# Layer-norm of upcoming chunks split into two halves and moved to an earlier step of the main loop

A Trainium2 kernel in Tile, reviewed for correctness before it was run.

## The reference

~~~python
import numpy as np
import jax
import jax.numpy as jnp
def _softmax(x, axis=-1):
    return jax.nn.softmax(x, axis=axis)
def _gelu(x):
    return jax.nn.gelu(x, approximate=True)
def _silu(x):
    return jax.nn.silu(x)
def _sigmoid(x):
    return jax.nn.sigmoid(x)
def _layernorm(x, axis=-1, eps=1e-05):
    m = jnp.mean(x, axis=axis, keepdims=True)
    v = jnp.var(x, axis=axis, keepdims=True)
    return (x - m) / jnp.sqrt(v + eps)
def _scatter_add(tgt, idx, src, axis=0):
    return tgt.at[idx].add(src)
def _segment_sum(src, seg, n):
    return jax.ops.segment_sum(src, seg, n)
kernel_name = 'mk_flamingo_gated_d1_seqx_r2_f318de'
def setup_inputs(seed: int=0):
    np.random.seed(seed)
    _w = jnp.asarray
    def _rec_inputs():
        import jax
        import jax.numpy as jnp
        _rk = jax.random.key(seed)
        x = -0.000125 + 0.9999 * jax.random.normal(jax.random.fold_in(_rk, 1), (8, 512, 2048), jnp.float32)
        _lenS = 512 - jax.random.randint(jax.random.fold_in(_rk, 7), (8,), 0, max(1, 512 // 4) + 1, jnp.int32)
        _lenS2 = 512 - jax.random.randint(jax.random.fold_in(_rk, 8), (8,), 0, max(1, 512 // 4) + 1, jnp.int32)
        _ctx_4096P = jax.random.normal(jax.random.fold_in(_rk, 11), (8, 16, 2048), jnp.float32)
        _ctx_4096c = jax.random.dirichlet(jax.random.fold_in(_rk, 511), 0.3 * jnp.ones((16,), jnp.float32), (8, 512))
        _ctx_4096t = jnp.einsum('bsk,bkd->bsd', _ctx_4096c, _ctx_4096P)
        _ctx_4096t = _ctx_4096t * jax.lax.rsqrt(jnp.mean(jnp.square(_ctx_4096t)) + 1e-12) * 0.953939
        ctx_4096 = -1.52775e-05 + 0.999936 * (_ctx_4096t + 0.3 * jax.random.normal(jax.random.fold_in(_rk, 611), (8, 512, 2048), jnp.float32))
        _validS = jnp.arange(512)[None, :] < _lenS[:, None]
        _validS2 = jnp.arange(512)[None, :] < _lenS2[:, None]
        _causal = jnp.tril(jnp.ones((512, 512), dtype=bool))
        mask_Bx1x4096_ff1 = jnp.where(jnp.ones((8, 1, 2048), dtype=bool), 1.0, 0.0).astype(jnp.float32)
        _g = jax.random.normal(jax.random.fold_in(_rk, 9001), (2, 1), jnp.float32)
        _g = jnp.sign(_g) * jnp.maximum(jnp.abs(_g), 1.0) + (_g == 0) * 1.0
        g_xattn = _g[0]
        g_ffn = _g[1]
        return (x, ctx_4096, mask_Bx1x4096_ff1, g_xattn, g_ffn)
    x, ctx_4096, mask_Bx1x4096_ff1, g_xattn, g_ffn = _rec_inputs()
    def _L0_xattn_setup():
        import jax, jax.numpy as jnp
        import numpy as np
        W = 128
        H = 8
        D = 512
        DK = D // 2
        def _to_patches(x):
            b, d, s = x.shape
            np_ = s // W
            return x.reshape(b, d, np_, W).transpose(0, 2, 1, 3).reshape(b * np_, d, W)
        key = jax.random.key(seed)
        ks = jax.random.split(key, 10)
        B, S = (8, 2048)
        qk = jax.random.normal(ks[0], (B, D, S), dtype=jnp.float32)
        v = jax.random.normal(ks[1], (B, D, S), dtype=jnp.float32)
        masks = jnp.ones((B, 1, S), dtype=jnp.float32)
        sc = 1.0 / np.sqrt(D)
        Wq = jax.random.normal(ks[2], (DK, D), dtype=jnp.float32) * sc
        bq = jnp.zeros((DK,), dtype=jnp.float32)
        Wk = jax.random.normal(ks[3], (DK, D), dtype=jnp.float32) * sc
        bk = jnp.zeros((DK,), dtype=jnp.float32)
        Wv = jax.random.normal(ks[4], (DK, D), dtype=jnp.float32) * sc
        bv = jnp.zeros((DK,), dtype=jnp.float32)
        Wo = jax.random.normal(ks[5], (D, DK), dtype=jnp.float32) * (1.0 / np.sqrt(DK))
        bo = jnp.zeros((D,), dtype=jnp.float32)
        return dict(qk=qk, v=v, masks=masks, Wq=Wq, bq=bq, Wk=Wk, bk=bk, Wv=Wv, bv=bv, Wo=Wo, bo=bo)
    _L0_xattn_all = _L0_xattn_setup()
    _L0_xattn_in = {k: v for k, v in _L0_xattn_all.items() if k in ('Wq', 'bq', 'Wk', 'bk', 'Wv', 'bv', 'Wo', 'bo')}
    del _L0_xattn_all
    def _L0_ffn_setup():
        import jax, jax.numpy as jnp
        import numpy as np
        K_TOP = 8
        key = jax.random.key(seed)
        k1, k2, k3 = jax.random.split(key, 3)
        B, S, H, E = (4, 2048, 2048, 64)
        hidden_states = jax.random.normal(k1, (B, S, H), dtype=jnp.float32)
        router_weight = jax.random.normal(k2, (E, H), dtype=jnp.float32)
        router_bias = jnp.zeros((E,), dtype=jnp.float32)
        expert_bias = jax.random.normal(k3, (E, H), dtype=jnp.float32) * 0.1
        return {'hidden_states': hidden_states, 'router_weight': router_weight, 'router_bias': router_bias, 'expert_bias': expert_bias}
    _L0_ffn_all = _L0_ffn_setup()
    _L0_ffn_in = {k: v for k, v in _L0_ffn_all.items() if k in ('router_weight', 'router_bias', 'expert_bias')}
    del _L0_ffn_all
    return {'x': x, 'ctx_4096': ctx_4096, 'mask_Bx1x4096_ff1': mask_Bx1x4096_ff1, 'g_xattn': g_xattn, 'g_ffn': g_ffn, 'L0_xattn_Wq': _L0_xattn_in['Wq'], 'L0_xattn_bq': _L0_xattn_in['bq'], 'L0_xattn_Wk': _L0_xattn_in['Wk'], 'L0_xattn_bk': _L0_xattn_in['bk'], 'L0_xattn_Wv': _L0_xattn_in['Wv'], 'L0_xattn_bv': _L0_xattn_in['bv'], 'L0_xattn_Wo': _L0_xattn_in['Wo'], 'L0_xattn_bo': _L0_xattn_in['bo'], 'L0_ffn_router_weight': _L0_ffn_in['router_weight'], 'L0_ffn_router_bias': _L0_ffn_in['router_bias'], 'L0_ffn_expert_bias': _L0_ffn_in['expert_bias']}
def reference(x, ctx_4096, mask_Bx1x4096_ff1, g_xattn, g_ffn, L0_xattn_Wq, L0_xattn_bq, L0_xattn_Wk, L0_xattn_bk, L0_xattn_Wv, L0_xattn_bv, L0_xattn_Wo, L0_xattn_bo, L0_ffn_router_weight, L0_ffn_router_bias, L0_ffn_expert_bias):
    import jax
    import jax.numpy as jnp
    def _L0_xattn_ref(qk, v, masks, Wq, bq, Wk, bk, Wv, bv, Wo, bo):
        import jax, jax.numpy as jnp
        import numpy as np
        W = 128
        H = 8
        D = 512
        DK = D // 2
        def _to_patches(x):
            b, d, s = x.shape
            np_ = s // W
            return x.reshape(b, d, np_, W).transpose(0, 2, 1, 3).reshape(b * np_, d, W)
        B, _, S = qk.shape
        np_ = S // W
        qp = _to_patches(qk)
        vp = _to_patches(v)
        mp = _to_patches(masks)
        q = jnp.einsum('ed,bdw->bew', Wq, qp) + bq[:, None]
        k = jnp.einsum('ed,bdw->bew', Wk, qp) + bk[:, None]
        val = jnp.einsum('ed,bdw->bew', Wv, vp) + bv[:, None]
        BN = q.shape[0]
        dh = DK // H
        qh = q.reshape(BN, H, dh, W)
        kh = k.reshape(BN, H, dh, W)
        vh = val.reshape(BN, H, dh, W)
        scores = jnp.einsum('bhdi,bhdj->bhij', qh, kh) / jnp.sqrt(jnp.asarray(dh, qh.dtype))
        scores = jnp.where(mp[:, :, None, :] > 0, scores, jnp.asarray(-1000000000.0, scores.dtype))
        attn = jax.nn.softmax(scores, axis=-1)
        o = jnp.einsum('bhij,bhdj->bhdi', attn, vh).reshape(BN, DK, W)
        o = jax.nn.gelu(o, approximate=False)
        out = jnp.einsum('de,bew->bdw', Wo, o) + bo[:, None]
        out = out.reshape(B, np_, D, W).transpose(0, 2, 1, 3).reshape(B, D, S)
        out = out * masks
        return out
    def _L0_ffn_ref(hidden_states, router_weight, router_bias, expert_bias):
        import jax, jax.numpy as jnp
        import numpy as np
        K_TOP = 8
        B, S, H = hidden_states.shape
        E = router_weight.shape[0]
        T = B * S
        flat = hidden_states.reshape(T, H)
        logits = jnp.einsum('th,eh->te', flat, router_weight) + router_bias
        scores = jax.nn.softmax(logits, axis=-1)
        topk_w, topk_idx = jax.lax.top_k(scores, K_TOP)
        w_sum = topk_w.sum(axis=-1, keepdims=True)
        w_dense = jnp.zeros((T, E), dtype=scores.dtype).at[jnp.arange(T)[:, None], topk_idx].add(topk_w)
        bias_mix = jnp.einsum('te,eh->th', w_dense, expert_bias)
        out = flat * w_sum + bias_mix
        return out.reshape(B, S, H)
    x = x + jnp.tanh(g_xattn[0]) * _L0_xattn_ref(_layernorm(x, axis=-1), ctx_4096, mask_Bx1x4096_ff1, L0_xattn_Wq, L0_xattn_bq, L0_xattn_Wk, L0_xattn_bk, L0_xattn_Wv, L0_xattn_bv, L0_xattn_Wo, L0_xattn_bo)
    x = x + jnp.tanh(g_ffn[0]) * _L0_ffn_ref(_layernorm(x, axis=-1), L0_ffn_router_weight, L0_ffn_router_bias, L0_ffn_expert_bias)
    return x
_drawn_inputs = setup_inputs
def setup_inputs(seed=0):
    import zlib
    import numpy as np
    out = dict(_drawn_inputs(seed))
    spreads = {'L0_xattn_bq': (0.0, 0.342),
     'L0_xattn_bk': (0.0, 0.8),
     'L0_xattn_bv': (0.0, 0.1),
     'L0_xattn_bo': (0.0, 0.1),
     'L0_ffn_router_bias': (0.0, 0.8)}
    factors = {}
    for name, (base, spread) in spreads.items():
        noise = np.random.default_rng([zlib.crc32(name.encode()), seed]).standard_normal(out[name].shape)
        drawn = base * np.exp(spread * noise) if base else spread * noise
        out[name] = jnp.asarray(drawn.astype(out[name].dtype))
    for name, factor in factors.items():
        out[name] = (out[name] * factor).astype(out[name].dtype)
    return out
~~~

## The kernel before

This version passed the check below.

~~~python
import math
from contextlib import ExitStack
import concourse.bass as bass
import concourse.tile as tile
from concourse import mybir
from concourse.masks import make_identity
from concourse._compat import with_exitstack
F32 = mybir.dt.float32
BF16 = mybir.dt.bfloat16
AF = mybir.ActivationFunctionType
ALU = mybir.AluOpType
AX = mybir.AxisListType
PSUM = bass.MemoryType.PSUM
P = 128
EPS = 1e-5
NEG = -1e9
def bf16_terms(value, n):
    import ml_dtypes
    terms = []
    for _ in range(n):
        t = float(ml_dtypes.bfloat16(value))
        terms.append(t)
        value -= t
    assert value == 0.0
    return terms
@with_exitstack
def flamingo_gated_kernel(
    ctx: ExitStack,
    tc: tile.TileContext,
    x: bass.AP,
    c: bass.AP,
    masks: bass.AP,
    g_xattn: bass.AP,
    g_ffn: bass.AP,
    wqT: bass.AP,
    bq: bass.AP,
    wkT: bass.AP,
    bk: bass.AP,
    wvT: bass.AP,
    bv: bass.AP,
    woT: bass.AP,
    bo: bass.AP,
    rwT: bass.AP,
    rb: bass.AP,
    eb: bass.AP,
    out: bass.AP,
):
    nc = tc.nc
    B, D, S = x.shape
    DK = wqT.shape[1]
    E = eb.shape[0]
    H = 8
    DH = DK // H
    W = P
    NM = D // P
    NE = DK // P
    HR = P // DH
    CW = 512
    NCH = S // CW
    NPP = 2
    HW = NPP * W
    NH = CW // HW
    NK = S // P
    KC = CW // P
    NC = B * NCH
    NG = NC * NH
    SPB = NCH * NH
    SW = 512
    scale = 1.0 / math.sqrt(DH)
    const = ctx.enter_context(tc.tile_pool(name="const", bufs=1))
    work = ctx.enter_context(tc.tile_pool(name="work", bufs=2))
    small = ctx.enter_context(tc.tile_pool(name="small", bufs=2))
    ps_sc = ctx.enter_context(tc.tile_pool(name="ps_sc", bufs=1, space=PSUM))
    ps_tr = ctx.enter_context(tc.tile_pool(name="ps_tr", bufs=2, space=PSUM))
    ps_mm = ctx.enter_context(tc.tile_pool(name="ps_mm", bufs=2, space=PSUM))
    ctx.enter_context(tc.manual_schedule())
    def columns(ch):
        return slice((ch % NCH) * CW, (ch % NCH + 1) * CW)
    def rows_of(t, b, cs):
        return t[b, :, cs].rearrange("(m p) s -> p m s", p=P)
    raw, xn, cxs, mks, xr = {}, {}, {}, {}, {}
    def load_raw(b, i):
        m, j = i // (S // SW), i % (S // SW)
        t = work.tile([P, SW], F32, tag="raw", name=f"raw_{b}_{i}")
        nc.sync.dma_start(t, x[b, m * P : (m + 1) * P, j * SW : (j + 1) * SW])
        raw[b, i] = t
    def load_xn(ch):
        t = work.tile([P, NM, CW], F32, tag="xn", name=f"xn_{ch}")
        nc.sync.dma_start(t, rows_of(x, ch // NCH, columns(ch)))
        xn[ch] = t
    def load_cx(ch, h, queue=nc.sync):
        t = work.tile([P, NM, HW], F32, tag="cx", name=f"cx_{ch}_{h}")
        s0 = (ch % NCH) * CW + h * HW
        queue.dma_start(t, rows_of(c, ch // NCH, slice(s0, s0 + HW)))
        cxs[ch, h] = t
    def load_mask(ch):
        t = work.tile([P, CW], F32, tag="mk", name=f"mk_{ch}", bufs=4)
        nc.sync.dma_start(t, masks[ch // NCH, :, columns(ch)].to_broadcast([P, CW]))
        mks[ch] = t
    def load_xr(ch, queue=nc.sync):
        t = work.tile([P, NM, CW], F32, tag="xr", name=f"xr_{ch}", bufs=6)
        queue.dma_start(t, rows_of(x, ch // NCH, columns(ch)))
        xr[ch] = t
    wv_sb = const.tile([P, NM, DK], F32, name="wv_sb")
    wq_sb = const.tile([P, NM, DK], F32, name="wq_sb")
    wk_sb = const.tile([P, NM, DK], F32, name="wk_sb")
    wo_sb = const.tile([P, NE, D], F32, name="wo_sb")
    rw_sb = const.tile([P, NK, E], F32, name="rw_sb")
    eb_sb = const.tile([2 * E, S], F32, name="eb_sb")
    bv_sb = const.tile([P, DK], F32, name="bv_sb")
    rb_sb = const.tile([P, E], F32, name="rb_sb")
    bq_sb = const.tile([P, NE], F32, name="bq_sb")
    bk_sb = const.tile([P, NE], F32, name="bk_sb")
    bo_sb = const.tile([P, NM], F32, name="bo_sb")
    gates = const.tile([P, 2], F32, name="gates")
    nc.scalar.dma_start(bv_sb, bv.partition_broadcast(P))
    nc.sync.dma_start(wv_sb, wvT.rearrange("(m p) e -> p m e", p=P))
    load_cx(0, 0, nc.scalar)
    load_xr(0)
    load_xr(1, nc.scalar)
    load_cx(0, 1)
    load_xr(2)
    load_xr(3, nc.scalar)
    nc.sync.dma_start(wq_sb, wqT.rearrange("(m p) e -> p m e", p=P))
    nc.scalar.dma_start(wk_sb, wkT.rearrange("(m p) e -> p m e", p=P))
    load_mask(0)
    with nc.allow_non_contiguous_dma(reason="short bias vectors onto partitions"):
        nc.scalar.dma_start(bq_sb, bq.rearrange("(t p) -> p t", p=P))
        nc.scalar.dma_start(bk_sb, bk.rearrange("(t p) -> p t", p=P))
        nc.scalar.dma_start(bo_sb, bo.rearrange("(t p) -> p t", p=P))
    nc.scalar.dma_start(gates[:, 0:1], g_xattn.partition_broadcast(P))
    nc.scalar.dma_start(gates[:, 1:2], g_ffn.partition_broadcast(P))
    nc.scalar.dma_start(rb_sb, rb.partition_broadcast(P))
    def load_later_weights():
        nc.sync.dma_start(wo_sb, woT.rearrange("(t p) d -> p t d", p=P))
        nc.sync.dma_start(rw_sb, rwT.rearrange("(k p) e -> p k e", p=P))
        for i in range(2):
            nc.sync.dma_start(eb_sb[i * E : (i + 1) * E, :], eb)
    ident = const.tile([P, P], F32, name="ident")
    make_identity(nc, ident)
    ident2 = const.tile([P, E], F32, name="ident2")
    for i in range(2):
        nc.vector.tensor_copy(
            ident2[i * E : (i + 1) * E, :], ident[i * E : (i + 1) * E, i * E : (i + 1) * E]
        )
    ones = const.tile([P, P], F32, name="ones")
    nc.vector.memset(ones, 1.0)
    negw = const.tile([P, P], BF16, name="negw")
    nc.vector.memset(negw, 0.0)
    terms = bf16_terms(NEG, 3)
    for r in range(HR):
        for i in reversed(range(3)):
            nc.vector.memset(negw[r * DH : r * DH + i + 1, :], terms[i])
    d1, d2 = slice(0, NM // 2), slice(NM // 2, NM)
    ws = [const.tile([P, NM // 2, DK], F32, name=f"ws{i}") for i in (1, 2, 4)]
    ws1, ws2, ws4 = ws
    w11, w12, w21, w22 = wk_sb[:, d1, :], wk_sb[:, d2, :], wq_sb[:, d1, :], wq_sb[:, d2, :]
    def weight_sums():
        nc.gpsimd.tensor_tensor(ws1, w21, w22, ALU.add)
        nc.gpsimd.tensor_tensor(ws2, ws1, w11, ALU.subtract)
        nc.gpsimd.tensor_tensor(ws4, w12, ws2, ALU.subtract)
    def weight_sums_in_place():
        nc.vector.tensor_tensor(w21, w11, w21, ALU.subtract)
        nc.vector.tensor_scalar(w22, w22, -1.0, None, ALU.mult)
    half = const.tile([P, NM], F32, name="half")
    nc.vector.memset(half, -0.5)
    tgates = const.tile([P, 2], F32, name="tgates")
    rwsum = const.tile([P, E], F32, name="rwsum")
    def prepare():
        nc.scalar.activation(tgates, gates, AF.Tanh)
        nc.vector.tensor_scalar_mul(bo_sb, bo_sb, tgates[:, 0:1])
        nc.gpsimd.tensor_scalar_mul(wo_sb, wo_sb, tgates[:, 0:1])
        nc.gpsimd.tensor_scalar_mul(eb_sb, eb_sb, tgates[:, 1:2])
        pr = ps_tr.tile([P, E], F32, tag="tr", name="pr")
        for k in range(NK):
            nc.tensor.matmul(pr, ones, rw_sb[:, k, :], start=(k == 0), stop=(k == NK - 1))
        nc.scalar.copy(rwsum, pr)
    st1, ln1, st2, lns, nmrs = {}, {}, {}, {}, {}
    def aggregate(st, n, name):
        mv = small.tile([P, NM, 2], F32, tag="mv", name=f"mv{name}", bufs=4)
        for m in range(NM):
            nc.vector.bn_aggr(mv[:, m, :], st[:, m, :n, :])
        v = small.tile([P, NM], F32, tag="var", name=f"v{name}")
        nc.vector.tensor_scalar(v, mv[:, :, 1], EPS, None, ALU.add)
        r = small.tile([P, NM], F32, tag="rstd", name=f"rs{name}", bufs=4)
        nc.gpsimd.tensor_tensor(r, v, half, ALU.pow)
        lns[name] = mv, v, r
    def refine(name):
        mv, v, r = lns.pop(name)
        y = small.tile([P, NM], F32, tag="newton", name=f"y{name}")
        nc.vector.tensor_tensor(y, r, r, ALU.mult)
        nc.vector.tensor_tensor(y, y, v, ALU.mult)
        nc.vector.tensor_scalar(y, y, -0.5, 1.5, ALU.mult, ALU.add)
        nc.vector.tensor_tensor(r, r, y, ALU.mult)
        nmean = small.tile([P, NM], F32, tag="nmean", name=f"nmean{name}", bufs=4)
        nc.vector.tensor_scalar(nmean, mv[:, :, 0], -1.0, None, ALU.mult)
        return nmean, r
    def statistics(b, m, piece, x_):
        if b not in st1:
            st1[b] = small.tile([P, NM, S // 512, 6], F32, tag="st1", name=f"st1_{b}")
        nc.vector.bn_stats(st1[b][:, m, piece, :], x_)
    def stats_x(b, i):
        per = S // SW
        m, j = i // per, i % per
        t = raw.pop((b, i))
        for k in range(SW // 512):
            statistics(b, m, j * (SW // 512) + k, t[:, k * 512 : (k + 1) * 512])
    def norm(ch, engines=None):
        nmean, rs = ln1[ch // NCH]
        if ch // NCH not in nmrs:
            nmr = small.tile([P, NM], F32, tag="nmr", name=f"nmr_{ch}")
            nc.vector.tensor_tensor(nmr, nmean, rs, ALU.mult)
            nmrs[ch // NCH] = nmr
        source = xn.get(ch)
        if source is None:
            source = xr[ch]
            xn[ch] = work.tile([P, NM, CW], F32, tag="xn", name=f"xn_{ch}")
        for m in range(NM):
            e = engines[m] if engines else nc.scalar
            if e is nc.scalar:
                e.activation(
                    xn[ch][:, m, :], source[:, m, :], AF.Identity,
                    bias=nmrs[ch // NCH][:, m : m + 1], scale=rs[:, m : m + 1],
                )
                continue
            e.tensor_scalar(
                xn[ch][:, m, :], source[:, m, :], nmean[:, m : m + 1], rs[:, m : m + 1],
                ALU.add, ALU.mult,
            )
    xts = {}
    c1, c2 = slice(0, CW // 2), slice(CW // 2, CW)
    def sums_of_x(ch, k):
        b11, b12 = xn[ch][:, d1, c1], xn[ch][:, d1, c2]
        b21, b22 = xn[ch][:, d2, c1], xn[ch][:, d2, c2]
        if k == 0:
            xts[ch] = work.tile([P, 3, NM // 2, CW // 2], F32, tag="xt", name=f"xt_{ch}", bufs=1)
        t2, t3, t4 = (xts[ch][:, i, :, :] for i in range(3))
        if k == 0:
            nc.gpsimd.tensor_tensor(t3, b22, b12, ALU.subtract)
        elif k == 1:
            nc.gpsimd.tensor_tensor(t2, t3, b11, ALU.add)
        else:
            nc.gpsimd.tensor_tensor(b12, b12, b11, ALU.subtract)
            nc.gpsimd.tensor_tensor(t4, t2, b21, ALU.subtract)
    qss, kss, vTs, m01s, mnegs = {}, {}, {}, {}, {}
    def mask(ch):
        m01 = work.tile([P, CW], F32, tag="m01", name=f"m01_{ch}", bufs=1)
        nc.vector.tensor_scalar(m01, mks[ch], 0.0, scale, ALU.is_gt, ALU.mult)
        mneg = work.tile([P, CW], BF16, tag="mneg", name=f"mneg_{ch}")
        nc.vector.tensor_scalar(mneg, m01, 0.0, None, ALU.is_equal)
        m01s[ch], mnegs[ch] = m01, mneg
        qss[ch] = work.tile([P, NE, CW], F32, tag="qs", name=f"qs_{ch}")
        kss[ch] = work.tile([P, NE, CW], F32, tag="ks", name=f"ks_{ch}")
    late = []
    def product(shape, name, r=None):
        if late:
            late.append(late.pop(0))
            r = late[0]
        if r is not None:
            return ps_sc.tile(shape, F32, tag=f"sc{r}", name=name)
        return ps_mm.tile(shape, F32, tag="mm", name=name)
    def projected(w_sb, ch, e, name):
        pt = product([P, CW], f"{name}_{ch}_{e}")
        for m in range(NM):
            nc.tensor.matmul(
                pt, w_sb[:, m, e * P : (e + 1) * P], xn[ch][:, m, :],
                start=(m == 0), stop=(m == NM - 1),
            )
        return pt
    def queries(ch, e):
        pq = projected(wq_sb, ch, e, "pq")
        nc.vector.tensor_scalar(qss[ch][:, e, :], pq, bq_sb[:, e : e + 1], None, ALU.add)
    def keys(ch, e):
        pk = projected(wk_sb, ch, e, "pk")
        nc.vector.scalar_tensor_tensor(
            kss[ch][:, e, :], pk, bk_sb[:, e : e + 1], m01s[ch], ALU.add, ALU.mult
        )
    def queries_and_keys(ch, e, between):
        es = slice(e * P, (e + 1) * P)
        x_, t_ = xn[ch], xts[ch]
        q, k = qss[ch][:, e, :], kss[ch][:, e, :]
        bq_, bk_, m01 = bq_sb[:, e : e + 1], bk_sb[:, e : e + 1], m01s[ch]
        s1, s5, u2, u4 = (
            work.tile([P, CW // 2], F32, tag=t, name=f"{t}_{ch}_{e}", bufs=1)
            for t in ("s1", "s5", "u2", "u4")
        )
        banks = [product([P, 2, CW // 2], f"qk_{ch}_{e}_0")]
        def block(i, w_, xb):
            out_ = banks[i // 2][:, i % 2, :]
            for j in range(NM // 2):
                nc.tensor.matmul(
                    out_, w_[:, j, es], xb[:, j, :], start=(j == 0), stop=(j == NM // 2 - 1)
                )
            return out_
        p1 = block(0, w11, x_[:, d1, c1])
        p6 = block(1, ws2, t_[:, 0, :, :])
        nc.vector.tensor_copy(s1, p1)
        nc.vector.tensor_tensor(u2, p6, s1, ALU.add)
        banks.append(product([P, 2, CW // 2], f"qk_{ch}_{e}_1"))
        p2 = block(2, w12, x_[:, d2, c1])
        p5 = block(3, ws1, x_[:, d1, c2])
        nc.vector.scalar_tensor_tensor(k[:, c1], p2, bk_, s1, ALU.add, ALU.add)
        nc.vector.tensor_copy(s5, p5)
        nc.gpsimd.tensor_tensor(u4, u2, s5, ALU.add)
        between(0)
        banks.append(product([P, 2, CW // 2], f"qk_{ch}_{e}_2"))
        p7 = block(4, w21, t_[:, 1, :, :])
        p3 = block(5, ws4, x_[:, d2, c2])
        u3 = work.tile([P, CW // 2], F32, tag="s1", name=f"u3_{ch}_{e}", bufs=1)
        nc.vector.scalar_tensor_tensor(u3, p7, bq_, u2, ALU.add, ALU.add)
        nc.gpsimd.tensor_tensor(q[:, c2], u3, s5, ALU.add)
        nc.vector.scalar_tensor_tensor(k[:, c2], p3, bk_, u4, ALU.add, ALU.add)
        between(1)
        banks.append(product([P, 2, CW // 2], f"qk_{ch}_{e}_3"))
        p4 = block(6, w22, t_[:, 2, :, :])
        nc.vector.tensor_tensor(q[:, c1], p4, u3, ALU.add)
        nc.vector.tensor_tensor(k, k, m01, ALU.mult)
    pvs = {}
    def values(ch, h, i, r=None):
        if i == 0:
            pvs[ch, h] = product([P, NPP, DK], f"pv_{ch}_{h}", r)
        cx, pv = cxs[ch, h], pvs[ch, h]
        for m in range(NM):
            nc.tensor.matmul(
                pv[:, i, :], cx[:, m, i * W : (i + 1) * W], wv_sb[:, m, :],
                start=(m == 0), stop=(m == NM - 1),
            )
    def values_out(ch, h):
        pv = pvs.pop((ch, h))
        del cxs[ch, h]
        vT = work.tile([P, NPP, DK], F32, tag="vT", name=f"vT_{ch}_{h}", bufs=4)
        nc.vector.tensor_tensor(vT, pv, bv_sb[:, None, :].to_broadcast([P, NPP, DK]), ALU.add)
        vTs[ch, h] = vT
    pairs = {}
    def scores(g):
        ch, h = g // NH, g % NH
        sc = [ps_sc.tile([P, NPP, NE, W], F32, tag=f"sc{r}", name=f"sc_{g}_{r}") for r in range(HR)]
        rows = [slice(r * DH, (r + 1) * DH) for r in range(HR)]
        bias = mnegs[ch][:, h * HW : (h + 1) * HW].rearrange("p (a w) -> p a w", w=W)
        for r in range(HR):
            nc.tensor.matmul(
                sc[r], negw[rows[r], :],
                bias[rows[r], :, None, :].to_broadcast([DH, NPP, NE, W]),
                start=True, stop=False,
            )
        for i in range(NPP):
            ws = slice(h * HW + i * W, h * HW + (i + 1) * W)
            for e in range(NE):
                for r in range(HR):
                    nc.tensor.matmul(
                        sc[r][:, i, e, :], qss[ch][rows[r], e, ws], kss[ch][rows[r], e, ws],
                        start=False, stop=(i == NPP - 1 and e == NE - 1),
                    )
        nmx = small.tile([P, HR, NPP, NE], F32, tag="nmx", name=f"nmx_{g}")
        at = [work.tile([P, H, W], F32, tag="at", name=f"at_{g}_{i}", bufs=4) for i in range(NPP)]
        rsum = small.tile([P, NPP, H], F32, tag="rsum", name=f"rsum_{g}")
        pairs[g] = {"sc": sc, "nmx": nmx, "at": at, "rsum": rsum, "atT": {}}
    def maxima(g, rs):
        p = pairs[g]
        for r in rs:
            nc.vector.tensor_reduce(p["nmx"][:, r, :, :], p["sc"][r], AX.X, ALU.max, negate=True)
    def exps(g, q):
        p = pairs[g]
        i = q // 2
        for r in (2 * (q % 2), 2 * (q % 2) + 1):
            for e in range(NE):
                h = e * HR + r
                nc.scalar.activation(
                    p["at"][i][:, h, :], p["sc"][r][:, i, e, :], AF.Exp,
                    bias=p["nmx"][:, r, i, e : e + 1], accum_out=p["rsum"][:, i, h : h + 1],
                )
    def divide(g, i, engine=None):
        p = pairs[g]
        rs = p["rsum"][:, i, :]
        nc.vector.reciprocal(rs, rs)
        (engine or nc.gpsimd).tensor_tensor(
            p["at"][i], p["at"][i], rs[:, :, None].to_broadcast([P, H, W]), ALU.mult
        )
    os_ = {}
    def turn(g, k):
        p = pairs[g]
        i, e = k // NE, k % NE
        if e == 0:
            p["atT"][i] = work.tile([P, H, W], F32, tag="atT", name=f"atT_{g}_{i}")
        pt = ps_tr.tile([P, HR, W], F32, tag="tr", name=f"pt_{g}_{k}")
        for r in range(HR):
            nc.tensor.transpose(pt[:, r, :], p["at"][i][:, e * HR + r, :], ident)
        p["pt"] = pt
    def turned(g, k):
        p = pairs[g]
        i, e = k // NE, k % NE
        nc.scalar.copy(p["atT"][i][:, e * HR : (e + 1) * HR, :], p.pop("pt"))
    def weigh(g):
        p = pairs[g]
        ch, hf = g // NH, g % NH
        if late:
            pa = product([P, NE, NPP, W], f"pa_{g}")
        else:
            pa = ps_tr.tile([P, NE, NPP, W], F32, tag="tr", name=f"pa_{g}")
        for i in range(NPP):
            for h in range(H):
                e, r = h // HR, h % HR
                nc.tensor.matmul(
                    pa[r * DH : (r + 1) * DH, e, i, :], vTs[ch, hf][:, i, h * DH : (h + 1) * DH],
                    p["atT"][i][:, h, :], start=True, stop=True,
                )
        p["pa"] = pa
    def weighed(g):
        ch, hf = g // NH, g % NH
        if hf == 0:
            os_[ch] = work.tile([P, NE, CW], F32, tag="o", name=f"o_{ch}")
        nc.scalar.copy(
            os_[ch][:, :, hf * HW : (hf + 1) * HW],
            pairs[g]["pa"].rearrange("p e i w -> p e (i w)"),
        )
        del pairs[g], vTs[ch, hf]
    x1T, lgT, pos, pls = {}, {}, {}, {}
    whole = slice(0, CW)
    halves = [slice(i * HW, (i + 1) * HW) for i in range(NH)]
    def gelu(ch, cs=whole):
        o = os_[ch][:, :, cs]
        nc.scalar.activation(o, o, AF.Gelu)
    def attend(ch, m, cs=whole, r=None):
        po = product([P, CW], f"po_{ch}_{m}_{cs.start}", r)
        for e in range(NE):
            nc.tensor.matmul(
                po[:, cs], wo_sb[:, e, m * P : (m + 1) * P], os_[ch][:, e, cs],
                start=(e == 0), stop=(e == NE - 1),
            )
        xc = xr[ch][:, m, cs]
        t = work.tile([P, CW], F32, tag="x1T", name=f"t_{ch}_{m}_{cs.start}", bufs=4)
        nc.vector.scalar_tensor_tensor(
            t[:, cs], po[:, cs], bo_sb[:, m : m + 1], mks[ch][:, cs], ALU.add, ALU.mult
        )
        nc.gpsimd.tensor_tensor(xc, t[:, cs], xc, ALU.add)
    st2n = {}
    def statistics2(ch, m, cs=whole):
        b = ch // NCH
        if b not in st2:
            st2[b] = small.tile([P, NM, NCH + 1, 6], F32, tag="st2", name=f"st2_{b}")
        n = st2n.get((b, m), 0)
        st2n[b, m] = n + 1
        nc.vector.bn_stats(st2[b][:, m, n, :], xr[ch][:, m, cs])
    def turn_x(ch, k):
        px = ps_tr.tile([P, NM, P], F32, tag="tr", name=f"px_{ch}_{k}")
        for m in range(NM):
            nc.tensor.transpose(px[:, m, :], xr[ch][:, m, k * P : (k + 1) * P], ident)
        t = work.tile([P, NM, P], F32, tag="x1T", name=f"x1T_{ch}_{k}", bufs=4)
        nc.scalar.copy(t, px)
        x1T[ch, k] = t
    def logits(ch):
        pl = product([P, D], f"pl_{ch}")
        for k in range(KC):
            rows = slice((k % 2) * E, (k % 2 + 1) * E)
            nc.tensor.matmul(
                pl[rows, :], rw_sb[:, (ch % NCH) * KC + k, :],
                x1T.pop((ch, k)).rearrange("p m d -> p (m d)"),
                start=(k < 2), stop=(k >= KC - 2),
            )
        pls[ch] = pl
    def logits_out(ch):
        b = ch // NCH
        pl = pls.pop(ch)
        if ch % NCH == 0:
            lgT[b] = work.tile([P, D], F32, tag="lgT", name=f"lgT_{b}", bufs=1)
            nc.vector.tensor_copy(lgT[b], pl)
        else:
            nc.vector.tensor_tensor(lgT[b], pl, lgT[b], ALU.add)
    experts = {}
    def gather(b):
        pg = ps_tr.tile([P, NM, E], F32, tag="tr", name=f"pg_{b}")
        t = lgT.pop(b)
        for m in range(NM):
            nc.tensor.matmul(
                pg[:, m, :], t[:, m * P : (m + 1) * P], ident2, start=True, stop=True
            )
        lg = small.tile([P, NM, E], F32, tag="lg", name=f"lg_{b}", bufs=1)
        nc.scalar.copy(lg, pg)
        experts[b]["lg"] = lg
    def choose(b):
        t = experts[b]
        lg, rs, nmean = t["lg"], t["rs"], t["nmean"]
        for m in range(NM):
            nc.vector.scalar_tensor_tensor(
                lg[:, m, :], rwsum, nmean[:, m : m + 1], lg[:, m, :], ALU.mult, ALU.add
            )
        for m in range(NM):
            nc.vector.scalar_tensor_tensor(
                lg[:, m, :], lg[:, m, :], rs[:, m : m + 1], rb_sb, ALU.mult, ALU.add
            )
        nm = small.tile([P, NM], F32, tag="nm", name=f"nm_{b}")
        nc.vector.tensor_reduce(nm, lg, AX.X, ALU.max, negate=True)
        es = small.tile([P, NM], F32, tag="es", name=f"es_{b}")
        t.update(es=es, nm=nm)
    def choose_exps(b):
        t = experts[b]
        lg, es, nm = t["lg"], t["es"], t["nm"]
        for m in range(NM):
            nc.scalar.activation(
                lg[:, m, :], lg[:, m, :], AF.Exp, bias=nm[:, m : m + 1],
                accum_out=es[:, m : m + 1],
            )
    def select(b):
        t = experts[b]
        lg, es = t["lg"], t["es"]
        nc.vector.reciprocal(es, es)
        nc.vector.tensor_tensor(lg, lg, es[:, :, None].to_broadcast([P, NM, E]), ALU.mult)
        top = small.tile([P, NM, 8], F32, tag="top", name=f"top_{b}")
        rest = small.tile([P, NM, E], F32, tag="rest", name=f"rest_{b}", bufs=1)
        for m in range(NM):
            nc.vector.max(top[:, m, :], lg[:, m, :])
        for m in range(NM):
            nc.vector.match_replace(rest[:, m, :], top[:, m, :], lg[:, m, :], 0.0)
        nc.vector.tensor_tensor(rest, lg, rest, ALU.subtract)
        a = small.tile([P, NM], F32, tag="xa", name=f"xa_{b}")
        d = small.tile([P, NM], F32, tag="xd", name=f"xd_{b}")
        nc.vector.tensor_reduce(a, top, AX.X, ALU.add)
        nc.vector.tensor_tensor(a, a, t["rs"], ALU.mult)
        nc.vector.tensor_scalar_mul(a, a, tgates[:, 1:2])
        nc.vector.tensor_tensor(d, a, t["nmean"], ALU.mult)
        nc.vector.tensor_scalar(a, a, 1.0, None, ALU.add)
        t.update(a=a, d=d, rest=rest)
    def turn_weights(b):
        t = experts[b]
        rest = t.pop("rest")
        wT = small.tile([P, NM // 2, P], F32, tag="wT", name=f"wT_{b}", bufs=1)
        pw = product([P, NM // 2, P], f"pw_{b}", None if late else 1)
        for mp in range(NM // 2):
            nc.tensor.transpose(
                pw[:, mp, :], rest[:, 2 * mp : 2 * mp + 2, :].rearrange("p m e -> p (m e)"), ident
            )
        nc.scalar.copy(wT, pw)
        t["wT"] = wT
    def scale_x(b, k, on_act=False):
        t = experts[b]
        j, mp = k // 2, k % 2
        for m in (2 * mp, 2 * mp + 1):
            xc = xr[b * NCH + j][:, m, :]
            a, d = t["a"][:, m : m + 1], t["d"][:, m : m + 1]
            if on_act:
                nc.scalar.activation(xc, xc, AF.Identity, bias=d, scale=a)
            else:
                nc.gpsimd.tensor_scalar(xc, xc, a, d, ALU.mult, ALU.add)
    def mix(b, k):
        t = experts[b]
        j, mp = k // 2, k % 2
        ch, js = b * NCH + j, slice(j * CW, (j + 1) * CW)
        pb = []
        for i in range(2):
            rows = slice(i * E, (i + 1) * E)
            pt = product([P, CW], f"pb_{b}_{k}_{i}")
            nc.tensor.matmul(pt, t["wT"][rows, mp, :], eb_sb[rows, js], start=True, stop=True)
            pb.append(pt)
        for i in range(2):
            xc = xr[ch][:, 2 * mp + i, :]
            nc.vector.tensor_tensor(xc, pb[i], xc, ALU.add)
        nc.sync.dma_start(
            rows_of(out, b, columns(ch))[:, 2 * mp : 2 * mp + 2, :],
            xr[ch][:, 2 * mp : 2 * mp + 2, :],
        )
        if mp == 1:
            del xr[ch]
    def whole_values(ch, h):
        for i in range(NPP):
            values(ch, h, i)
        values_out(ch, h)
    def piece_of_first(j):
        for m in range(NM):
            statistics(0, m, j, xr[j][:, m, :])
    for i in range(NPP):
        values(0, 0, i)
    load_cx(1, 0)
    piece_of_first(0)
    values_out(0, 0)
    piece_of_first(1)
    for i in range(NPP):
        values(0, 1, i)
    load_cx(1, 1)
    load_later_weights()
    piece_of_first(2)
    values_out(0, 1)
    piece_of_first(3)
    aggregate(st1.pop(0), S // 512, "1_0")
    mask(0)
    ln1[0] = refine("1_0")
    norm(0, [nc.vector, nc.gpsimd] * 2)
    for i in range(NPP):
        values(1, 0, i)
    values_out(1, 0)
    weight_sums()
    for e in range(NE):
        queries(0, e)
    weight_sums_in_place()
    norm(1, [nc.gpsimd] * 4)
    sums_of_x(1, 0)
    for e in range(NE):
        keys(0, e)
    sums_of_x(1, 1)
    sums_of_x(1, 2)
    whole_values(1, 1)
    nc.scalar.activation(tgates, gates, AF.Tanh)
    nc.vector.tensor_scalar_mul(bo_sb, bo_sb, tgates[:, 0:1])
    load_mask(1)
    NPIECE = NM * S // SW
    queue = [(b, i) for b in range(1, B) for i in range(NPIECE)]
    for i in range(2):
        load_raw(*queue.pop(0))
    def router_sums():
        pr = ps_tr.tile([P, E], F32, tag="tr", name="pr")
        for k in range(NK):
            nc.tensor.matmul(pr, ones, rw_sb[:, k, :], start=(k == 0), stop=(k == NK - 1))
        nc.scalar.copy(rwsum, pr)
    LAG = 12
    PER = NPIECE // SPB
    last = NC - 1
    pieces_left = [(b, i) for b in range(1, B) for i in range(NPIECE)]
    for g in range(NG - NH):
        ch, h = g // NH, g % NH
        even = h == 0
        nxt = ch + 1
        g1 = g - 1 if g >= 1 else None
        g2 = g - 2 if g >= 2 else None
        n_pieces = [2, 4, 4, 3, 3][g] if g < 5 else PER
        pieces = [pieces_left.pop(0) for _ in range(n_pieces) if pieces_left]
        mb, mk = (g - LAG) // SPB, (g - LAG) % SPB
        steps = [mk] if mb >= 0 else []
        xch = ch - 2 if even and ch >= 2 else None
        lch = ch - 2 if not even and ch >= 2 else None
        pch = ch - 1 if not even and ch >= 1 else None
        vals = [] if nxt in (1, last) else [(nxt, h)]
        b4 = ch // NCH - 1
        fin = g % SPB if b4 >= 0 else None
        def turn_(k):
            if g1 is not None:
                turn(g1, k)
                turned(g1, k)
        def turn_x_(k):
            if xch is not None:
                turn_x(xch, k)
        if even:
            if nxt > 1:
                load_cx(nxt, 1)
            if nxt < last and nxt + 1 >= NCH:
                load_xn(nxt + 1)
        elif nxt < last:
            load_cx(nxt + 1, 0)
        if even and NCH <= ch - 1:
            load_xr(ch - 1)
        scores(g)
        if g2 is not None:
            weigh(g2)
            weighed(g2)
        maxima(g, (0, 1))
        maxima(g, (2, 3))
        exps(g, 0)
        if even:
            if xch is not None:
                for m in (2, 3):
                    attend(xch, m)
                del os_[xch], mks[xch]
            exps(g, 1)
            mask(nxt)
            turn_(0)
            turn_(1)
            exps(g, 2)
            exps(g, 3)
            if fin != 4:
                for k in steps:
                    scale_x(mb, k)
            divide(g, 0)
            if g == 0:
                load_mask(2)
        else:
            if lch is not None:
                logits(lch)
                logits_out(lch)
            turn_(0)
            if fin == 5 and b4 + 2 < B:
                aggregate(st1.pop(b4 + 2), S // 512, f"1_{b4 + 2}")
            if g == 5:
                aggregate(st1.pop(1), S // 512, "1_1")
            for k in steps:
                scale_x(mb, k)
            if pch is not None:
                gelu(pch)
        def between(i):
            if even:
                turn_x_(i)
            elif i == 0:
                turn_(1)
                exps(g, 1)
                if fin == 3:
                    gather(b4)
            else:
                exps(g, 2)
                turn_(2)
                if pch is not None and nxt < last:
                    load_mask(nxt + 1)
        queries_and_keys(nxt, h, between)
        if not even:
            exps(g, 3)
            divide(g, 0)
        if fin == 5 and b4 + 2 < B:
            ln1[b4 + 2] = refine(f"1_{b4 + 2}")
        if g == 5:
            ln1[1] = refine("1_1")
        if fin == 3:
            choose(b4)
        if not even and nxt < last:
            norm(nxt + 1)
            sums_of_x(nxt + 1, 0)
        divide(g, 1)
        if fin == 4:
            select(b4)
        if even and xch is not None:
            for m in range(NM):
                statistics2(xch, m)
        def stats():
            for b, i in pieces:
                stats_x(b, i)
                if queue:
                    load_raw(*queue.pop(0))
        if fin != 4:
            stats()
        if fin == 2:
            aggregate(st2.pop(b4), NCH, f"2_{b4}")
        if even:
            turn_x_(2)
            for c_, h_ in vals:
                values(c_, h_, 0, 0)
                turn_(2)
                values(c_, h_, 1)
            if not vals:
                turn_(2)
            for c_, h_ in vals:
                values_out(c_, h_)
            if fin == 4:
                stats()
            turn_x_(3)
            if fin == 4:
                turn_weights(b4)
            turn_(3)
            if fin == 4:
                for k in steps:
                    scale_x(mb, k)
            if fin == 2:
                nmean, rs = refine(f"2_{b4}")
                experts[b4] = {"nmean": nmean, "rs": rs}
        else:
            turn_(3)
            if fin == 3:
                choose_exps(b4)
            for c_, h_ in vals:
                values(c_, h_, 0, 0)
                values(c_, h_, 1)
                values_out(c_, h_)
            if pch is not None:
                for m in (0, 1):
                    attend(pch, m, r=m + 1)
            if nxt < last:
                sums_of_x(nxt + 1, 1)
                sums_of_x(nxt + 1, 2)
        if g == 1:
            router_sums()
            nc.gpsimd.tensor_scalar_mul(wo_sb, wo_sb, tgates[:, 0:1])
        if g == 3:
            nc.gpsimd.tensor_scalar_mul(eb_sb, eb_sb, tgates[:, 1:2])
        for k in steps:
            mix(mb, k)
    z, b, h0 = last, B - 1, NG - NH
    load_xr(z - 1)
    scores(h0)
    weigh(h0 - 2)
    weighed(h0 - 2)
    maxima(h0, (0, 1))
    maxima(h0, (2, 3))
    exps(h0, 0)
    for m in (2, 3):
        attend(z - 2, m)
    for k in (2, 3):
        scale_x(b - 1, k)
    exps(h0, 1)
    divide(h0, 0)
    turn(h0 - 1, 0)
    turned(h0 - 1, 0)
    values(z, 0, 0)
    turn(h0 - 1, 1)
    turned(h0 - 1, 1)
    values(z, 0, 1)
    values_out(z, 0)
    exps(h0, 2)
    exps(h0, 3)
    divide(h0, 1)
    turn_x(z - 2, 0)
    values(z, 1, 0)
    turn_x(z - 2, 1)
    values(z, 1, 1)
    values_out(z, 1)
    for m in range(NM):
        statistics2(z - 2, m)
    turn(h0 - 1, 2)
    turned(h0 - 1, 2)
    turn_x(z - 2, 2)
    mix(b - 1, 2)
    turn(h0 - 1, 3)
    turned(h0 - 1, 3)
    turn_x(z - 2, 3)
    mix(b - 1, 3)
    load_xr(z)
    g = h0 + 1
    scores(g)
    weigh(g - 2)
    weighed(g - 2)
    maxima(g, (0, 1))
    maxima(g, (2, 3))
    logits(z - 2)
    logits_out(z - 2)
    exps(g, 0)
    for k in (0, 1):
        turn(g - 1, k)
        turned(g - 1, k)
    exps(g, 1)
    divide(g, 0)
    for k in (2, 3):
        turn(g - 1, k)
        turned(g - 1, k)
    exps(g, 2)
    for k in (4, 5, 6, 7):
        scale_x(b - 1, k)
    mix(b - 1, 4)
    weigh(g - 1)
    weighed(g - 1)
    exps(g, 3)
    divide(g, 1)
    for k in (0, 1):
        turn(g, k)
        turned(g, k)
    gelu(z - 1)
    mix(b - 1, 5)
    for k in (2, 3):
        turn(g, k)
        turned(g, k)
    late += [0, 1, 2, 3, None, None]
    weigh(g)
    weighed(g)
    gelu(z)
    mix(b - 1, 6)
    for m in range(NM):
        attend(z - 1, m)
    mix(b - 1, 7)
    for k in range(KC):
        attend(z, k)
        turn_x(z - 1, k)
    spare = small.tile([P, 1], F32, name="spare")
    nc.scalar.activation(spare, half[:, 0:1], AF.Exp)
    logits(z - 1)
    logits_out(z - 1)
    for m in range(NM):
        statistics2(z - 1, m)
        statistics2(z, m)
    for k in range(KC):
        turn_x(z, k)
    aggregate(st2.pop(b), NCH, f"2_{b}")
    logits(z)
    logits_out(z)
    nmean, rs = refine(f"2_{b}")
    experts[b] = {"nmean": nmean, "rs": rs}
    gather(b)
    choose(b)
    choose_exps(b)
    select(b)
    turn_weights(b)
    for k in range(2 * NCH):
        scale_x(b, k, k % 2 == 0)
    for k in range(2 * NCH):
        mix(b, k)
_TRANSPOSED = ["L0_xattn_Wq", "L0_xattn_Wk", "L0_xattn_Wv", "L0_xattn_Wo", "L0_ffn_router_weight"]
_INS = [
    "x", "ctx_4096", "mask_Bx1x4096_ff1", "g_xattn", "g_ffn",
    "L0_xattn_Wq", "L0_xattn_bq", "L0_xattn_Wk", "L0_xattn_bk", "L0_xattn_Wv", "L0_xattn_bv",
    "L0_xattn_Wo", "L0_xattn_bo",
    "L0_ffn_router_weight", "L0_ffn_router_bias", "L0_ffn_expert_bias",
]
_OUT = ((8, 512, 2048), "float32")
def kernel(**inputs):
    import numpy as np
    import concourse.bacc as bacc
    from concourse.bass_utils import run_bass_kernel_spmd
    nc = bacc.Bacc("TRN2", target_bir_lowering=False, num_devices=1)
    arrays, args = {}, []
    for name in _INS:
        a = np.asarray(inputs[name])
        a = np.ascontiguousarray(a.T if name in _TRANSPOSED else a)
        arrays[f"in_{name}"] = a
        args.append(
            nc.dram_tensor(f"in_{name}", a.shape, mybir.dt.from_np(a.dtype), kind="ExternalInput").ap()
        )
    shape, dtype = _OUT
    res = nc.dram_tensor(
        "out_dram", shape, mybir.dt.from_np(np.dtype(dtype)), kind="ExternalOutput"
    ).ap()
    with tile.TileContext(nc) as tc:
        flamingo_gated_kernel(tc, *args, res)
    r = run_bass_kernel_spmd(nc, [arrays], core_ids=[0])
    return r.results[0]["out_dram"]
~~~

## The change

The normalisation of a chunk used to be issued as four ScalarE activations late in the odd step, just before the sums that consume it. The new version lets `norm` take a subset of the four row blocks. For every chunk from 2 on that does not open a new batch, it issues the blocks in two pairs during the even step, where ScalarE has room between transposes. Batch-opening chunks keep their place in the odd step because their statistics are only refined there, and `divide(g, 1)` now goes ahead of that work.

~~~diff
--- before.py
+++ after.py
@@ -204,19 +204,18 @@
         m, j = i // per, i % per
         t = raw.pop((b, i))
         for k in range(SW // 512):
             statistics(b, m, j * (SW // 512) + k, t[:, k * 512 : (k + 1) * 512])
-    def norm(ch, engines=None):
+    def norm(ch, ms=range(NM), engines=None):
         nmean, rs = ln1[ch // NCH]
         if ch // NCH not in nmrs:
             nmr = small.tile([P, NM], F32, tag="nmr", name=f"nmr_{ch}")
             nc.vector.tensor_tensor(nmr, nmean, rs, ALU.mult)
             nmrs[ch // NCH] = nmr
-        source = xn.get(ch)
-        if source is None:
-            source = xr[ch]
+        source = xr[ch] if ch < NCH else xn[ch]
+        if ch not in xn:
             xn[ch] = work.tile([P, NM, CW], F32, tag="xn", name=f"xn_{ch}")
-        for m in range(NM):
+        for m in ms:
             e = engines[m] if engines else nc.scalar
             if e is nc.scalar:
                 e.activation(
                     xn[ch][:, m, :], source[:, m, :], AF.Identity,
@@ -582,17 +581,17 @@
     piece_of_first(3)
     aggregate(st1.pop(0), S // 512, "1_0")
     mask(0)
     ln1[0] = refine("1_0")
-    norm(0, [nc.vector, nc.gpsimd] * 2)
+    norm(0, engines=[nc.vector, nc.gpsimd] * 2)
     for i in range(NPP):
         values(1, 0, i)
     values_out(1, 0)
     weight_sums()
     for e in range(NE):
         queries(0, e)
     weight_sums_in_place()
-    norm(1, [nc.gpsimd] * 4)
+    norm(1, engines=[nc.gpsimd] * 4)
     sums_of_x(1, 0)
     for e in range(NE):
         keys(0, e)
     sums_of_x(1, 1)
@@ -705,12 +704,13 @@
         if g == 5:
             ln1[1] = refine("1_1")
         if fin == 3:
             choose(b4)
+        divide(g, 1)
         if not even and nxt < last:
-            norm(nxt + 1)
+            if (nxt + 1) % NCH == 0:
+                norm(nxt + 1)
             sums_of_x(nxt + 1, 0)
-        divide(g, 1)
         if fin == 4:
             select(b4)
         if even and xch is not None:
             for m in range(NM):
@@ -731,16 +731,20 @@
                 turn_(2)
                 values(c_, h_, 1)
             if not vals:
                 turn_(2)
+            if nxt < last and (nxt + 1) % NCH:
+                norm(nxt + 1, (0, 1))
             for c_, h_ in vals:
                 values_out(c_, h_)
             if fin == 4:
                 stats()
             turn_x_(3)
             if fin == 4:
                 turn_weights(b4)
             turn_(3)
+            if nxt < last and (nxt + 1) % NCH:
+                norm(nxt + 1, (2, 3))
             if fin == 4:
                 for k in steps:
                     scale_x(mb, k)
             if fin == 2:
~~~

## The check

The check is the build for the chip, then a run in the instruction-level simulator with its race detector on. The run must end, and the outputs must be finite and agree with the reference within bounds. The ways it can end:

A. it passes
B. a data race: two accesses to the same memory (SBUF, PSUM or DRAM) that nothing orders, a PSUM bank conflict among them
C. a semaphore race: a wait that different increments can meet, or an increment or clear that is not ordered with a wait and can change what the wait sees
D. deadlock or hang: instructions wait on each other for ever, whether the build finds the cycle, the simulator stops, or the run times out
E. NaN or inf turns up in an output or on the way
F. wrong values: finite, but they differ from the reference by more than the check allows
G. a read of memory that was never written or still holds another tile's data, or an access out of bounds
H. the build refuses the kernel: no space, an operand or instruction that the hardware rules do not allow, or a check of the builder such as low-precision accumulation
I. the chip stops the program with an error

## The review, before the run

With `CW = 512`: `NCH = 4`, `NH = 2`, `NC = 32`, `last = 31`, and the loop runs g = 0..61.

**Coverage: each block once.** For `g` ≥ 1 the normalisation is in place, so a block done twice or skipped gives wrong values. The odd step acts on `(nxt + 1) % NCH == 0` and the even step on the complement. Chunks 2 and 3 are normalised at g = 0 and 2, chunk 4 at g = 5, chunks 5, 6 and 7 at g = 6, 8 and 10, and chunk 8 at g = 13. Chunk 31 comes at g = 58. The pairs `(0, 1)` and `(2, 3)` are disjoint and complete. At nxt = 31 nothing is normalised, which is correct.

**Choice of source.** The old test, `xn.get(ch)` being None, would break on the second half of a batch-0 chunk, because `xn[ch]` exists by then and blocks 2 and 3 are unwritten. The new line `source = xr[ch] if ch < NCH else xn[ch]` takes `xr` for both halves. `xr[2]` and `xr[3]` are loaded in the prologue. `attend` first overwrites them at g = 7 or later, after g = 0 and 2.

For `ch >= NCH`, `load_xn(nxt + 1)` is issued at the head of the same even step, under `nxt + 1 >= NCH`. So `xn[ch]` exists, and the DMA precedes the activation in program order. ScalarE may stall on it, which costs only time.

**Statistics ready.** This is the least trusted place, since `norm` moved earlier.
- `ln1[1]` is set at g = 5, before `norm(4)` in that step. Its first early use is `norm(5)` at g = 6.
- `ln1[b4 + 2]` is set at `fin == 5`, for example g = 13 for batch 2. `norm(8)` follows in that step, and `norm(9)` comes at g = 14.
- `nmrs[b]` is created by the batch-opening call, and by `norm(0)` for batch 0. It is last used at g = 8b+2, while the next one is made at 8b+5, so two buffers suffice.
- `rstd` and `nmean` have four buffers, and their last use by `norm` only moves earlier.

**`xn` slots, bufs=2.** When chunk nxt+1 takes a slot, it displaces chunk nxt-1 = ch. The last readers of `xn[ch]` are `queries_and_keys(ch, 0..1)` in the two preceding steps. For g = 0, `xn[2]` displaces `xn[0]`, whose readers `queries(0, e)` and `keys(0, e)` are in the prologue. For g = 2, `xn[3]` displaces `xn[1]`, read at g = 0 and 1. `xn[nxt]` stays in the other slot while the odd step still reads it.

**`xt`, bufs=1.** `sums_of_x(nxt + 1, 0)` still follows `queries_and_keys(nxt, 1)`, the last reader of the previous `xts`. It also follows all four normalised blocks.

**Moved `divide(g, 1)`.** All of `exps(g, 2)` and `exps(g, 3)` are issued before it in both parities. It touches `at` and `rsum` only, so exchanging it with `norm` and `sums_of_x` changes no data dependence.

**Deadlock.** Every wait that a new activation needs points backwards in program order: the DMA, the slot release and `nmr`. The PE's `ps_tr` slots are freed by ScalarE copies issued earlier. No slot release depends on an accessor placed after the new first write, so no cycle forms.

**Races and PSUM.** No PSUM tile or manual semaphore is added. Tile tracks the ScalarE writes to `xn`, the GpSimd sums and the PE reads. The in-place `b12` update in `sums_of_x` comes after the norms.

**Calls and resources.** Both prologue calls pass `engines=` by keyword, so the new second parameter does not swallow the list. No new tag, size or buffer count appears, so SBUF use is unchanged. Tile names stay unique because `if ch not in xn` allocates once.

**Numerics.** Each element gets the same activation with the same scale and bias on the same engine as before, so outputs should be identical. `Identity` is a cheap filler function; the Trainium skill's "ScalarE: Activation LUTs" says such functions sit in every table set. Interleaving it with `Exp` copies is therefore harmless.

Chances: A 95%, B 1%, C 0.5%, D 1%, E 0.3%, F 1%, G 0.7%, H 0.4%, I 0.1%.

Forecast: A

## The result

The version passed the check. It also gave the right result on a Trainium2 chip.

## An earlier try

An earlier version of this change read memory that it had not written, or went out of bounds:

~~~text
RuntimeError: Attempt to read data for sbuf tensor xn_2_387 (id: 75) accessed memory that's potentially conflicting with
  - xn_0_213 (line 217, id: 50)
~~~

From that version to this one:

~~~diff
--- before.py
+++ after.py
@@ -211,9 +211,8 @@
             nmr = small.tile([P, NM], F32, tag="nmr", name=f"nmr_{ch}")
             nc.vector.tensor_tensor(nmr, nmean, rs, ALU.mult)
             nmrs[ch // NCH] = nmr
-        source = xn.get(ch)
-        if source is None:
-            source = xr[ch]
+        source = xr[ch] if ch < NCH else xn[ch]
+        if ch not in xn:
             xn[ch] = work.tile([P, NM, CW], F32, tag="xn", name=f"xn_{ch}")
         for m in ms:
             e = engines[m] if engines else nc.scalar
~~~

## Which parts matter

Each of these was run through the same check:

- the change without its part at lines 214 to 218 (from `source = xn.get(ch)`) of the kernel before: passed the check
- the change without its part at lines 586 to 586 (from `norm(0, [nc.vector, nc.gpsimd] * 2)`) of the kernel before: was refused by the build ("ValueError: Slice must be None, int, slice, DynSlice, or RuntimeValue /   line 907, in kernel: flamingo_gated_kernel(tc, *args, res) /   line 585, in flamingo_gated_kernel: norm(0, [nc.vector, nc.gpsimd] * 2)")

## Why

For chunks from 2 on that do not open a batch, the change splits one pass over four row blocks into two calls; for chunks 2 and 3 the second comes when the chunk's tile is only half written. Several places could have broken.

**Where the second half reads from.** For batch 0, `xn[ch]` does not exist until `norm` allocates it, and the data sits in `xr[ch]`. At g = 0 (`nxt` = 1), `norm(2, (0, 1))` allocates `xn[2]` and writes blocks 0 and 1.

The old test `source = xn.get(ch)` would then return the half-written tile to `norm(2, (2, 3))`. With two buffers, `xn[0]` and `xn[1]` come first, so `xn[2]` sits in the slot of `xn[0]`. Blocks 2 and 3 there still belong to `xn[0]`.

The earlier try did this and stopped: reading `xn_2_387` was "potentially conflicting with" `xn_0_213 (line 217, id: 50)`. The lines that cure it are `source = xr[ch] if ch < NCH else xn[ch]` and `if ch not in xn:`. The first picks the source by batch, not by whether a tile exists; the second allocates the tile once.

**The run without lines 214 to 218.** It passed, and this does not contradict the earlier try. Those five lines include the loop header. Leaving them out restores `for m in range(NM):` together with the old test, so the first call writes all four blocks and nothing unwritten is read.

The second call then normalises all four blocks again, in place. The inputs have mean near 0 and spread near 1: over rows of 2048 the mean strays by about 1/sqrt(2048) = 0.022 and the spread by about 1/sqrt(4096) = 0.016. A second pass therefore moves most values by a few per cent of the spread on a typical row. The check accepted that. This explanation is read from the code; no error size is printed. In the full version each block is normalised once, since `for m in ms` runs over (0, 1) and then (2, 3).

**The new parameter.** `ms` now precedes `engines`. The run that left `norm(0, [nc.vector, nc.gpsimd] * 2)` unchanged was refused with "Slice must be None, int, slice, DynSlice, or RuntimeValue", because an engine became the index in `xn[ch][:, m, :]`. The keyword `engines=` in both prologue calls avoids this.

**Statistics and slots.** A batch-opening chunk stays in the odd step, behind `if (nxt + 1) % NCH == 0:`, because `ln1` for the new batch is filled there: at g = 5 for batch 1, and at `fin == 5` afterwards. Normalising chunk 4 at g = 4 would look up `ln1[1]` before it exists and raise a KeyError while the kernel is built (not run).

Taking the `xn` slot one step earlier is safe. `xn[3]`, first written at g = 2, displaces `xn[1]`, whose last readers are the `queries_and_keys` calls of g = 0 and 1. For later batches `load_xn` already took the slot at the head of the even step. The readers in `sums_of_x` still follow both halves in code order, and Tile orders them on the tile.

**What is not settled.** No run isolates the move of `divide(g, 1)`, either half call, or the `(nxt + 1) % NCH` tests. Their safety rests on the whole version passing and on reading the code. No timing is shown, so whether the earlier placement helps is open. The check is also shown to be weak against a repeated normalisation, so a pass alone does not prove that each block is done once.

## On a chip

The version also gave the right result on a Trainium2 chip, so correctness there is reported for that run; its speed is not shown. One thing to confirm on a chip in general is activation tables: the Trainium skill, "ScalarE: Activation LUTs", says a function missing from the active set yields plausible wrong numbers without a fault, though a compiler pass normally places the load and functions such as identity are in every set.

## The review in hindsight

The forecast of A was right. The deciding step was "The old test, `xn.get(ch)` being None, would break on the second half of a batch-0 chunk, because `xn[ch]` exists by then and blocks 2 and 3 are unwritten", followed by the check that the new line takes `xr` for both halves. The earlier try failed at that place. The keyword point, that the second parameter "does not swallow the list", was confirmed by the refused build.

One sentence was wrong in two ways: "For `g` ≥ 1 the normalisation is in place, so a block done twice or skipped gives wrong values." Chunk 3, normalised at g = 2, is still read from `xr`; work in place starts with chunk 4 at g = 5.

It also assumed that a second normalisation would matter to the check. The run without lines 214 to 218 normalises blocks twice and passed. The input line `x = -0.000125 + 0.9999 * jax.random.normal(...)` suggests why: a layer-norm of such rows is nearly the identity. The coverage count itself was correct, so the forecast did not depend on the slip.

## What to carry to other kernels

When a whole-tile step is split into several calls, look for any test that infers state from whether the tile exists: after the first call it exists but is only partly written, as the earlier try showed. When a parameter is inserted before an old one, check every positional call. Before relying on a check to catch a repeated step, ask whether the inputs make that step nearly an identity; here blocks normalised twice still passed.
